# A change to a kernel

A Trainium2 kernel in Tile for eight cores. Each change is traced through the code before it is run; then its result is given, and at the end why.

## The inputs

From the reference program:

~~~python
kernel_name = 'mk_recurrent_d1_jaxref_r4_78e0d2'
~~~

The reference program's inputs, by name, type and shape, before any split over the cores:

~~~text
L0_attn_x: bfloat16 [8, 512, 512]
L0_attn_Wq: bfloat16 [512, 512]
L0_attn_Wk: bfloat16 [512, 512]
L0_attn_Wv: bfloat16 [512, 512]
L0_attn_Wo: bfloat16 [512, 512]
L0_attn_Wg1: bfloat16 [512, 32]
L0_attn_Wg2: bfloat16 [32, 512]
L0_attn_norm_weight: bfloat16 [512]
L0_ffn_gate_w: bfloat16 [16, 512]
L0_ffn_Wg: bfloat16 [16, 512, 128]
L0_ffn_Wu: bfloat16 [16, 512, 128]
L0_ffn_Wd: bfloat16 [16, 128, 512]
L0_ffn_sWg: bfloat16 [512, 128]
L0_ffn_sWu: bfloat16 [512, 128]
L0_ffn_sWd: bfloat16 [128, 512]
L0_ffn_shared_gate_w: bfloat16 [512, 1]
~~~

## The kernel

This version passes the check below. Lines that stand in the diff are not repeated here, as marked.

~~~python
from contextlib import ExitStack
import numpy as np
import ml_dtypes
import concourse.bass as bass
import concourse.tile as tile
from concourse import mybir
from concourse.libnrt import PhysicalAddress, logical_to_physical_core_id
from concourse.replica_groups import get_dma_mask_from_physical
BF = mybir.dt.bfloat16
F32 = mybir.dt.float32
ACT = mybir.ActivationFunctionType
ALU = mybir.AluOpType
D = 512
T = 512
H = 16
HD = 32
C = 128
# ... lines 18 to 23 stand in the diff
    bf = ml_dtypes.bfloat16
    slope = 2.0 ** (-8.0 * (np.arange(H) + 1.0) / H)
    half = HD // 2
    theta = 10000.0 ** (-2.0 * np.arange(half) / HD)
    ang = np.arange(T)[:, None] * theta[None, :]
    cos, sin = np.cos(ang), np.sin(ang)
    cos32 = np.concatenate([cos, cos], 1)
    sin32 = np.concatenate([-sin, sin], 1)
    p = np.arange(128)
    i = np.arange(C, dtype=np.float64)
    tab = {}
    tab["ident"] = np.eye(128)
    tab["ones"] = np.ones((128, 128))
# ... lines 37 to 42 stand in the diff
    tab["decq"] = np.stack([decq[4 * j + p // 32] for j in range(4)], 1).reshape(128, 4 * C)
    tab["deck"] = np.exp(-slope[None] * (C - 1.0 - i[:, None]))
    tab["mask"] = (p[:, None] // 32 == p[None] // 32).astype(np.float64)
    lam = np.exp(-slope * C)
    tab["lam"] = np.stack([lam[4 * j + p // 32] for j in range(4)], 1)
    diff = i[None, :] - i[:, None]
# ... lines 49 to 55 stand in the diff
            at += tab[k].shape[1]
        packs.append((np.concatenate([tab[k] for k in names], 1).astype(np.float32).astype(bf), off))
    return packs
def _rsqrt(nc, eng, pool, out, v, shape, steps):
# ... lines 60 to 73 stand in the diff
    x = ins["L0_attn_x"]
    packs = _tables()
    with ExitStack() as ctx:
        wp = ctx.enter_context(tc.tile_pool(name="wp", bufs=1))
        act = ctx.enter_context(tc.tile_pool(name="act", bufs=1))
        tmp = ctx.enter_context(tc.tile_pool(name="tmp", bufs=2))
        psA = ctx.enter_context(tc.tile_pool(name="psA", bufs=4, space=bass.MemoryType.PSUM))
        psM = ctx.enter_context(tc.tile_pool(name="psM", bufs=2, space=bass.MemoryType.PSUM))
        psC = ctx.enter_context(tc.tile_pool(name="psC", bufs=2, space=bass.MemoryType.PSUM))
        def bankA(shape, dt=F32):
            return psA.tile(shape, dt, name="A")
        def bankM(shape, dt=F32):
            return psM.tile(shape, dt, name="M")
        def bankC(shape, dt=F32):
            return psC.tile(shape, dt, name="C")
        xs = act.tile([128, NT, D], BF, name="xs")
        xv = x[0].rearrange("(c p) d -> p c d", p=128)
        const = {}
        def load_pack(i, eng):
            arr, off = packs[i]
            t = wp.tile(list(arr.shape), BF, name=f"pack{i}")
            eng.dma_start(out=t[:], in_=nc.inline_tensor(arr, name=f"ctab{i}")[:, :])
            for k, (a, n) in off.items():
                const[k] = t[:, a : a + n]
        def load_w(name, n):
# ... lines 99 to 110 stand in the diff
        nc.scalar.dma_start(out=gw16[:], in_=ins["L0_ffn_gate_w"][:, :])
        nc.sync.dma_start(out=xs[:, 2, :], in_=xv[:, 2, :])
# ... lines 113 to 147 stand in the diff
        rstd = act.tile([128, NT], F32, name="rstd")
        nmean = act.tile([128, NT], F32, name="nmean")
        xn = [tmp.tile([128, D], BF, name="xn", bufs=4) for _ in range(NT)]
        xT = act.tile([128, 4, T], BF, name="xT")
        xnT = act.tile([128, 4, T], BF, name="xnT")
        st = {}
        def stats(t):
            st[t] = tmp.tile([128, 6], F32, name="st", bufs=4)
            nc.vector.bn_stats(st[t][:], xs[:, t, :])
        def spread(ts):
            us = slice(ts[0], ts[-1] + 1)
            for t in ts:
                nc.vector.bn_aggr(mv[:, t, :], st[t][:])
            nc.scalar.activation(sd[:, us], mv[:, us, 1], ACT.Sqrt, bias=eps[:])
        def norm(ts):
            us = slice(ts[0], ts[-1] + 1)
            nc.vector.reciprocal(rstd[:, us], sd[:, us])
            for t in ts:
# ... lines 166 to 171 stand in the diff
            for c in range(4):
                nc.tensor.transpose(px[:, c, :], sv[:, c, :], ident)
            nc.scalar.copy(dst, px[:])
        kr = act.tile([128, NT, D], BF, name="kr")
        qr = {}
        qkT = act.tile([128, 2, 4, T], BF, name="qkT")
        qd = act.tile([128, 4, T], BF, name="qd")
        vs = act.tile([128, NT, D], BF, name="vs")
        vd = act.tile([128, 3, D], BF, name="vd")
        g1 = act.tile([HD, T], BF, name="g1")
        th = act.tile([128, NT, D], BF, name="th")
        qk = {}
        def proj(t, w):
            pp = bankA([128, D])
            for c in range(4):
                nc.tensor.matmul(pp[:], xnT[:, c, tsl[t]], w[:, c, :], start=c == 0, stop=c == 3)
            return pp
        def gate(t):
            pg = bankM([128, D])
            nc.tensor.matmul(pg[:], g1[:, tsl[t]], wg2[:], start=True, stop=True)
# ... lines 192 to 203 stand in the diff
            for a in range(2):
                nc.vector.tensor_mul(
                    t2[:, :, a, :], sv[:, :, 1 - a, :], sk[:, a, :].unsqueeze(1).to_broadcast([128, 2 * H, 16])
                )
            nc.vector.tensor_mul(t1, t1, cosb)
            qr[t] = tmp.tile([128, D], BF, name="qr")
            for a, dst in ((0, qr[t][:]), (1, kr[:, t, :])):
                hh = slice(a * H, a * H + H)
                nc.vector.tensor_add(
                    dst,
                    t1[:, hh].rearrange("p h d -> p (h d)"),
                    t2[:, hh].rearrange("p h a d -> p (h a d)"),
                )
        def qk_T(t):
            pT = bankC([128, 2, 4, 128], BF)
            for a in range(2):
                for j in range(4):
# ... lines 221 to 233 stand in the diff
                )
        gwT = act.tile([128, 4, E + 1], BF, name="gwT")
        csum = act.tile([128, E + 1], F32, name="csum")
# ... lines 237 to 249 stand in the diff
            transpose_x(xn[t][:], xnT[:, :, tsl[t]], bankC)
        def logits():
            pl = bankC([128, NT, 32])
            for t in range(NT):
                for c in range(4):
                    nc.tensor.matmul(pl[:, t, : E + 1], xT[:, c, tsl[t]], gwT[:, c, :], start=c == 0, stop=c == 3)
            for t in range(NT):
# ... lines 257 to 263 stand in the diff
                nc.vector.max_index(i8[:, t, :], m8[:, t, :], L[:, t, :E])
        ctx.enter_context(
            tc.manual_schedule(
                engines={mybir.EngineType.PE, mybir.EngineType.Activation, mybir.EngineType.DVE}
            )
        )
        nc.scalar.activation(sd[:, 0:1], eps[:], ACT.Sqrt)
        raw_T(0)
        stats(0)
        spread([0])
        stats(1)
        norm([0])
        raw_T(1)
        norm_T(0)
        pt = bankC([128, 4, E], BF)
        gv = gw16[:].rearrange("e (p c) -> e c p", c=4)
        for c in range(4):
            nc.tensor.transpose(pt[:, c, :], gv[:, c, :], ident[:E, :E])
        stats(2)
        stats(3)
        spread([1, 2, 3])
# ... lines 285 to 408 stand in the diff
            pT = bankC([128, 4, 128], BF)
            for b in range(4):
                nc.tensor.transpose(pT[:, b, :], hs[t][:, b].rearrange("p k g -> p (k g)"), ident)
            hT[t] = tmp.tile([128, 4, 128], BF, name="hT")
            nc.scalar.copy(hT[t][:], pT[:])
        def flip_shared(t):
            pT = bankC([128, 128], BF)
            nc.tensor.transpose(pT[:], hsh[t][:], ident)
            hshT[t] = tmp.tile([128, 128], BF, name="hshT")
            nc.scalar.copy(hshT[t][:], pT[:])
        def down(t):
            def go():
                parts = 2 if t == NT - 1 else 1
                n = D // parts
                for i in range(parts):
                    cols = slice(i * n, (i + 1) * n)
                    acc = bankC([128, n])
                    for b in range(4):
                        nc.tensor.matmul_sparse(
                            acc[:], hT[t][:, b, :], tagd[:, t, :], ed[:, :, b, cols], start=b == 0, stop=False
                        )
                    nc.tensor.matmul(acc[:], hshT[t][:], swd[:, cols], start=False, stop=True)
                    gs[t, i] = tmp.tile([128, n], BF, name="gs")
                    nc.scalar.activation(gs[t, i][:], acc[:], ACT.Silu)
# ... lines 433 to 457 stand in the diff
                    units.pop(0)()
        S = act.tile([128, 3, 4, 128], BF, name="S")
        dT = const["dT"].rearrange("p (h j t) -> p h j t", h=4, j=4)
        maskb = const["mask"].unsqueeze(1).to_broadcast([128, 4, 128])
        lamb = const["lam"].unsqueeze(2).to_broadcast([128, 4, 128])
        def state(c):
            pS = bankC([128, 4, 128])
            for j in range(4):
                js = slice(j * 128, (j + 1) * 128)
                nc.tensor.matmul(pS[:, j, :], kr[:, c, js], vd[:, c, js], start=True, stop=True)
# ... lines 468 to 480 stand in the diff
                    hp = slice(32 * h, 32 * h + 32)
                    nc.tensor.matmul(
                        psc[h][:, j, :], qkT[hp, 1, j, tsl[c]], qkT[hp, 0, j, tsl[c]], start=True, stop=True
                    )
            sc[c] = tmp.tile([128, 4, 4, C], BF, name="sc")
# ... lines 486 to 494 stand in the diff
                if c > 0:
                    nc.tensor.matmul(
                        po[:, j * 128 : (j + 1) * 128],
                        qd[:, j, tsl[c]],
                        S[:, c - 1, j, :],
                        start=True,
                        stop=True,
                        skip_group_check=True,
                    )
                for h in range(4):
                    hs_ = slice((4 * j + h) * HD, (4 * j + h + 1) * HD)
                    nc.tensor.matmul(
# ... lines 507 to 525 stand in the diff
            for j in range(4):
                nc.tensor.transpose(pT[:, j, :], ov[:, j * 128 : (j + 1) * 128], ident)
            oT[c] = tmp.tile([128, 4, 128], BF, name="oT")
            nc.scalar.copy(oT[c][:], pT[:])
        def wout(c):
            pw = bankC([128, D])
            for j in range(4):
                nc.tensor.matmul(pw[:], oT[c][:, j, :], wo[:, j, :], start=j == 0, stop=j == 3)
            nc.scalar.copy(th[:, c, :], pw[:])
            done.add(("att", c))
            if ("moe", c, 0) in done:
                final(c, 0, slice(0, D))
        ov = out.rearrange("b (c p) d -> p b c d", p=128)
        with tc.collective(replica_groups=[list(range(8))], shared_outs=[recv[:]], sems=NT + 1) as cc:
            sent = []
            def final(t, i, cols):
                if ("moe", t, i) not in done or ("att", t) not in done:
                    return
                g, n = gs[t, i], len(sent)
                nc.vector.tensor_mul(g[:], g[:], th[:, t, cols])
                nc.vector.tensor_add(xs[:, t, cols], g[:], xs[:, t, cols])
                for arm in tc.SwitchCoreId([mybir.EngineType.Pool], n=128):
                    rank = arm.logical % 8
                    dst = logical_to_physical_core_id(arm.logical - rank, arm.node_id_4, trn_type="TRN2")
                    pa = PhysicalAddress.from_phys(dst)
                    mask = get_dma_mask_from_physical(arm.pa.phys, dst)
                    if rank:
                        cc.remote_dma(
                            recv[:, rank - 1, t, cols],
                            xs[:, t, cols],
                            remote_sem=cc.sems[n],
                            pid=pa.pnc,
                            routing_id=pa.rid,
                            dma_engine_mask=mask,
                        )
                    else:
                        if not sent:
                            cc.wait_entry_barrier(synchronizes=[recv[:, 0, 0, :]])
                        cc.wait_inc(cc.sems[n], 3 * 16 + 4 * 8, acquire=[recv[:, :, t, cols]])
                sent.append(t)
                for arm in tc.SwitchCoreId([mybir.EngineType.SP], n=128):
# ... lines 567 to 591 stand in the diff
~~~

## The check

Each version is built for the chip and then run in the instruction-level simulator with its race detector on. The run must end, and the outputs must be finite and agree with the reference within bounds. A version can fail by a data race, a semaphore race, a deadlock, NaN or inf, wrong values, a read of memory that it has not written, or a refusal by the build. The simulator fills memory that was never written with NaN and refuses most reads of bytes that still belong to an earlier tile. Tile gives a tile its slot at its first write; tiles of one tag take their slots in the order in which the code first writes them, while other ready work may be reordered; a deadlock over slots is found when the kernel is built.

## Change 1, to the kernel above

~~~diff
--- before.py
+++ after.py
@@ -18,6 +18,7 @@
 NT = 4
 E = 16
 F = 128
+SL = 11
 def input_shard_spec():
     return {"L0_attn_x": (("core_a", "core_b", "hbm"), None, None)}
 def _tables():
@@ -37,6 +38,11 @@
     nib = np.zeros((128, 32))
     nib[p, (127 - p) // 4] = 16.0 ** ((127 - p) % 4)
     tab["nib"] = nib
+    tab["utri"] = (p[:, None] < p[None]).astype(np.float64)
+    tab["iota"] = np.tile(np.arange(128.0), (128, 1))
+    tab["thr"] = np.tile(128.0 * np.arange(8), (128, 1))
+    tab["tri"] = np.tile((np.arange(4)[None] < np.arange(4)[:, None]).astype(np.float64).reshape(1, 16), (128, 1))
+    tab["tok"] = p[:, None] + 128.0 * (np.arange(16)[None] // 4 % 2)
     tab["cos"] = cos32.reshape(NT, C, HD).transpose(1, 0, 2).reshape(C, NT * HD)
     tab["sin"] = sin32.reshape(NT, C, HD).transpose(1, 0, 2).reshape(C, NT * HD)
     decq = np.exp(-slope[:, None] * (i[None] + 1.0))
@@ -49,7 +55,7 @@
     dt = np.where(diff[None] >= 0, np.exp(-slope[:, None, None] * np.maximum(diff, 0)[None]), 0.0)
     tab["dT"] = dt.reshape(4, 4, C, C).transpose(2, 1, 0, 3).reshape(C, H * C)
     packs = []
-    for names in (["ident", "ones", "nib"], ["cos", "sin", "decq", "deck", "mask", "lam"], ["dT"]):
+    for names in (["ident"], ["ones", "nib", "utri", "iota", "thr", "tri", "tok"], ["cos", "sin", "decq", "deck", "mask", "lam"], ["dT"]):
         off, at = {}, 0
         for k in names:
             off[k] = (at, tab[k].shape[1])
@@ -60,14 +66,12 @@
     I32 = mybir.dt.int32
     y = pool.tile(shape, F32, name="rsy")
     a = pool.tile(shape, F32, name="rsa")
-    nc.vector.tensor_scalar(y[:].bitcast(I32), v.bitcast(I32), 1, None, ALU.arith_shift_right)
-    nc.vector.tensor_scalar(y[:].bitcast(I32), y[:].bitcast(I32), -1, 0x5F3759DF, ALU.mult, ALU.add)
+    yield eng.tensor_scalar(y[:].bitcast(I32), v.bitcast(I32), 1, None, ALU.arith_shift_right)
+    yield eng.tensor_scalar(y[:].bitcast(I32), y[:].bitcast(I32), -1, 0x5F3759DF, ALU.mult, ALU.add)
     for k in range(steps):
-        o = out if k == steps - 1 else y[:]
-        eng.tensor_mul(a[:], y[:], y[:])
-        eng.tensor_mul(a[:], a[:], v)
-        eng.tensor_scalar(a[:], a[:], -0.5, 1.5, ALU.mult, ALU.add)
-        eng.tensor_mul(o, a[:], y[:])
+        yield eng.tensor_mul(a[:], y[:], y[:])
+        yield eng.scalar_tensor_tensor(a[:], a[:], -0.5, v, ALU.mult, ALU.mult)
+        yield eng.scalar_tensor_tensor(out if k == steps - 1 else y[:], a[:], 1.5, y[:], ALU.add, ALU.mult)
 def kernel(tc, ins, outs):
     nc = tc.nc
     out = outs[0]
@@ -99,12 +103,15 @@
             t = wp.tile([128, 4, n], BF, name=name)
             nc.sync.dma_start(out=t[:], in_=ins[name][:, :].rearrange("(p c) n -> p c n", c=4))
             return t
-        xq = act.tile([128, 4, 4, T], BF, name="xq")
         eps = act.tile([128, 1], F32, name="eps")
         sd = act.tile([128, NT], F32, name="sd")
+        ex = act.tile([128, NT, 5, 4], BF, name="ex")
         nc.vector.memset(eps[:], 1e-5)
+        nc.gpsimd.memset(ex[:], 0.0)
         gw16 = wp.tile([E, D], BF, name="gw16")
         sgw = wp.tile([128, 4], BF, name="sgw")
+        qtag = wp.tile([128, 1], F32, name="qtag")
+        qtag_np = (17476.0 * (np.arange(128) // 32)).astype(np.float32).reshape(128, 1)
         nc.sync.dma_start(out=xs[:, 0, :], in_=xv[:, 0, :])
         load_pack(0, nc.scalar)
         nc.sync.dma_start(out=xs[:, 1, :], in_=xv[:, 1, :])
@@ -113,35 +120,38 @@
         nc.scalar.dma_start(out=xs[:, 3, :], in_=xv[:, 3, :])
         wq = load_w("L0_attn_Wq", D)
         nc.gpsimd.dma_start(out=sgw[:], in_=ins["L0_ffn_shared_gate_w"].rearrange("(p c) o -> p (c o)", c=4))
-        nc.gpsimd.memset(xq[:], 0.0)
+        load_pack(1, nc.scalar)
+        nc.gpsimd.dma_start(out=qtag[:], in_=nc.inline_tensor(qtag_np, name="qtagc")[:, :])
         wk = load_w("L0_attn_Wk", D)
-        load_pack(1, nc.sync)
         wv = load_w("L0_attn_Wv", D)
+        load_pack(2, nc.sync)
         wg1 = load_w("L0_attn_Wg1", HD)
         wg2 = wp.tile([HD, D], BF, name="wg2")
         nc.sync.dma_start(out=wg2[:], in_=ins["L0_attn_Wg2"][:, :])
-        eg = wp.tile([128, 4, 4, 4, F], BF, name="eg")
-        eu = wp.tile([128, 4, 4, 4, F], BF, name="eu")
-        ed = wp.tile([128, 4, 4, D], BF, name="ed")
-        def load_e(dst, name):
-            for j in range(4):
-                src = ins[name][4 * j : 4 * j + 4].rearrange("r (q g c) f -> g r q (c f)", q=4, c=4)
-                nc.sync.dma_start(out=dst[32 * j : 32 * j + 32].rearrange("g r q c f -> g r q (c f)"), in_=src)
-        load_e(eg, "L0_ffn_Wg")
-        load_pack(2, nc.sync)
+        eg = wp.tile([128, E, 4, F], BF, name="eg")
+        eu = wp.tile([128, E, 4, F], BF, name="eu")
+        for e in range(0, E, 2):
+            for dst, name in ((eg, "L0_ffn_Wg"), (eu, "L0_ffn_Wu")):
+                nc.sync.dma_start(
+                    out=dst[:, e : e + 2].rearrange("p e c f -> p e (c f)"),
+                    in_=ins[name][e : e + 2].rearrange("e (p c) f -> p e (c f)", c=4),
+                )
+        load_pack(3, nc.sync)
+        nw = wp.tile([128, 4], BF, name="nw")
+        nc.sync.dma_start(out=nw[:], in_=ins["L0_attn_norm_weight"].rearrange("(j p) -> p j", p=128))
         wo = wp.tile([128, 4, D], BF, name="wo")
         nc.sync.dma_start(out=wo[:], in_=ins["L0_attn_Wo"][:, :].rearrange("(j p) n -> p j n", p=128))
-        nw = wp.tile([128, 4], BF, name="nw")
-        nc.sync.dma_start(out=nw[:], in_=ins["L0_attn_norm_weight"].rearrange("(j p) -> p j", p=128))
-        load_e(eu, "L0_ffn_Wu")
         sw = wp.tile([128, 4, 2, F], BF, name="sw")
         nc.sync.dma_start(out=sw[:, :, 0], in_=ins["L0_ffn_sWg"].rearrange("(p c) n -> p c n", c=4))
         nc.sync.dma_start(out=sw[:, :, 1], in_=ins["L0_ffn_sWu"].rearrange("(p c) n -> p c n", c=4))
         swd = wp.tile([F, D], BF, name="swd")
         nc.sync.dma_start(out=swd[:], in_=ins["L0_ffn_sWd"][:, :])
+        ed = wp.tile([128, 4, 4, D], BF, name="ed")
         for j in range(4):
             src = ins["L0_ffn_Wd"][4 * j : 4 * j + 4].rearrange("r (b g) d -> g r b d", g=32)
             nc.sync.dma_start(out=ed[32 * j : 32 * j + 32], in_=src)
+        xrow = [nc.dram_tensor(f"xrow{h}", [256, D], BF) for h in range(2)]
+        hrow = [nc.dram_tensor(f"hrow{h}", [SL * 128, F], BF) for h in range(2)]
         ident = const["ident"]
         tsl = [slice(t * 128, (t + 1) * 128) for t in range(NT)]
         mv = act.tile([128, NT, 2], F32, name="mv")
@@ -166,6 +176,7 @@
                 nc.vector.tensor_scalar(
                     xn[t][:], xs[:, t, :], mv[:, t, 0:1], rstd[:, t : t + 1], ALU.subtract, ALU.mult
                 )
+                nc.gpsimd.dma_start(out=xrow[t // 2][t % 2 * 128 : t % 2 * 128 + 128, :], in_=xn[t][:])
         def transpose_x(src, dst, bank):
             px = bank([128, 4, 128], BF)
             sv = src.rearrange("t (p c) -> t c p", c=4)
@@ -192,12 +203,12 @@
             nc.scalar.activation(th[:, t, :], pg[:], ACT.Tanh, scale=0.5)
         def proj_qk(t, a):
             if a == 0:
-                qk[t] = tmp.tile([128, 2, D], BF, name="qks")
+                qk[t] = tmp.tile([128, 2, D], BF, name="qks", bufs=4)
             nc.scalar.activation(qk[t][:, a, :], proj(t, (wq, wk)[a])[:], ACT.Silu)
         def rot(t):
             s = qk[t]
             t1 = s[:].rearrange("p q (h d) -> p (q h) d", d=HD)
-            t2 = tmp.tile([128, 2 * H, 2, 16], BF, name="t2")
+            t2 = tmp.tile([128, 2 * H, 2, 16], BF, name="t2", bufs=1)
             sv = s[:].rearrange("p q (h a d) -> p (q h) a d", a=2, d=16)
             cosb = const["cos"][:, t * HD : (t + 1) * HD].unsqueeze(1).to_broadcast([128, 2 * H, HD])
             sk = const["sin"][:, t * HD : (t + 1) * HD].rearrange("p (a d) -> p a d", a=2)
@@ -221,13 +232,13 @@
                     nc.tensor.transpose(pT[:, a, j, :], (qr[t][:], kr[:, t, :])[a][:, j * 128 : (j + 1) * 128], ident)
             nc.scalar.copy(qkT[:, :, :, tsl[t]], pT[:])
             if t > 0:
-                nc.gpsimd.tensor_mul(
+                nc.vector.tensor_mul(
                     qd[:, :, tsl[t]], qkT[:, 0, :, tsl[t]], const["decq"].rearrange("p (j t) -> p j t", j=4)
                 )
         def proj_v(t):
             nc.scalar.copy(vs[:, t, :], proj(t, wv)[:])
             if t < 3:
-                nc.gpsimd.tensor_mul(
+                nc.vector.tensor_mul(
                     vd[:, t, :].rearrange("p (h d) -> p h d", d=HD),
                     vs[:, t, :].rearrange("p (h d) -> p h d", d=HD),
                     const["deck"].unsqueeze(2).to_broadcast([128, H, HD]),
@@ -237,13 +248,173 @@
         L = act.tile([128, NT, E + 1], F32, name="L")
         m8 = act.tile([128, NT, 8], F32, name="m8")
         i8 = act.tile([128, NT, 8], mybir.dt.uint32, name="i8")
+        I32, U16 = mybir.dt.int32, mybir.dt.uint16
+        AX = mybir.AxisListType.X
         dv = act.tile([128, NT, 4], F32, name="dv")
         sm = act.tile([128, NT], F32, name="sm")
         cw = act.tile([128, NT, 5], F32, name="cw")
-        ef = act.tile([128, NT, 4], BF, name="ef")
-        R = act.tile([128, NT * 4, 32], BF, name="R")
-        tagk = act.tile([128, NT, 4, 32], mybir.dt.uint16, name="tagk")
-        tagd = act.tile([128, NT, 32], mybir.dt.uint16, name="tagd")
+        ef = act.tile([128, NT, 4], F32, name="ef")
+        gf = act.tile([128, NT, 4], F32, name="gf")
+        e4 = act.tile([128, NT, 4], F32, name="e4")
+        oh = act.tile([128, NT, 4, 4], BF, name="oh")
+        big = act.tile([128, 2, 4, 8], F32, name="big")
+        tgl = act.tile([128, 2, 4], F32, name="tgl")
+        prod = act.tile([128, 2, 4, 4], F32, name="prod")
+        bs = act.tile([128, 2, 4], F32, name="bs")
+        posg = act.tile([128, NT, 4], F32, name="posg")
+        sl = act.tile([128, NT, 4, 4], F32, name="sl")
+        slot = act.tile([128, NT, 4], I32, name="slot")
+        tli = act.tile([128, 16], I32, name="tli")
+        psi = act.tile([128, 16], I32, name="psi")
+        tlf = act.tile([128, 16], F32, name="tlf")
+        psf = act.tile([128, 16], F32, name="psf")
+        oht = act.tile([128, 16, SL], BF, name="oht")
+        info = act.tile([128, 16, 2, SL], BF, name="info")
+        ohp = xT[:].rearrange("p c (a m) -> p (c a) m", m=128)
+        gidx = act.tile([128, 2, SL], I32, name="gidx")
+        e4s = act.tile([128, 2, SL], BF, name="e4s")
+        R = act.tile([128, 2 * SL, 32], BF, name="R")
+        Rd = act.tile([128, 16, 32], BF, name="Rd")
+        ge = act.tile([1, 2, SL, 3], F32, name="ge")
+        gr = act.tile([1, 2, SL], F32, name="gr")
+        goff = act.tile([1, 2, SL], I32, name="goff")
+        tags = act.tile([128, 2 * SL, 32], U16, name="tags")
+        tagd = act.tile([128, NT, 32], U16, name="tagd")
+        xg = {}
+        def select():
+            nc.vector.tensor_copy(ef[:], i8[:, :, :4])
+            nc.vector.tensor_scalar(gf[:], ef[:], 4.0, None, ALU.is_ge)
+            nc.vector.scalar_tensor_tensor(gf[:], ef[:], 8.0, gf[:], ALU.is_ge, ALU.add)
+            nc.vector.scalar_tensor_tensor(gf[:], ef[:], 12.0, gf[:], ALU.is_ge, ALU.add)
+            nc.vector.tensor_tensor(
+                oh[:],
+                gf[:].unsqueeze(3).to_broadcast([128, NT, 4, 4]),
+                const["iota"][:, :4].unsqueeze(1).unsqueeze(1).to_broadcast([128, NT, 4, 4]),
+                ALU.is_equal,
+            )
+            for k in range(4):
+                nc.vector.tensor_add(ex[:, :, k + 1, :], ex[:, :, k, :], oh[:, :, k, :])
+            pcnt = bankC([128, 24])
+            for t in range(NT):
+                o = pcnt[:, 4 * t : 4 * t + 4]
+                nc.tensor.matmul(o, const["utri"], ex[:, t, 4, :], start=True, stop=t % 2 == 0)
+                if t % 2:
+                    nc.tensor.matmul(o, const["ones"], ex[:, t - 1, 4, :], start=False, stop=True)
+            for h in range(2):
+                for u in range(2):
+                    nc.tensor.matmul(
+                        pcnt[:, 16 + 4 * h : 20 + 4 * h], const["ones"], ex[:, 2 * h + u, 4, :], start=u == 0, stop=u == 1
+                    )
+            nc.vector.tensor_tensor(
+                big[:].rearrange("p h g m -> p (h g) m"),
+                pcnt[:, 16:24].unsqueeze(2).to_broadcast([128, 8, 8]),
+                const["thr"].unsqueeze(1).to_broadcast([128, 8, 8]),
+                ALU.is_gt,
+            )
+            nc.vector.tensor_reduce(tgl[:], big[:], AX, ALU.add)
+            nc.vector.tensor_mul(
+                prod[:],
+                tgl[:].unsqueeze(2).to_broadcast([128, 2, 4, 4]),
+                const["tri"].rearrange("p (g h) -> p g h", g=4).unsqueeze(1).to_broadcast([128, 2, 4, 4]),
+            )
+            nc.vector.tensor_reduce(bs[:], prod[:], AX, ALU.add)
+            for h in range(2):
+                nc.vector.scalar_tensor_tensor(
+                    posg[:, 2 * h : 2 * h + 2, :],
+                    bs[:, h, :].unsqueeze(1).to_broadcast([128, 2, 4]),
+                    128.0,
+                    pcnt[:, 8 * h : 8 * h + 8].rearrange("p (u g) -> p u g", u=2),
+                    ALU.mult,
+                    ALU.add,
+                )
+            nc.vector.tensor_add(sl[:], ex[:, :, :4, :], posg[:].unsqueeze(2).to_broadcast([128, NT, 4, 4]))
+            nc.vector.tensor_mul(sl[:], sl[:], oh[:])
+            with nc.allow_low_precision("slot numbers are small integers"):
+                nc.vector.tensor_reduce(slot[:], sl[:], AX, ALU.add)
+            sf = slot[:].rearrange("p t k -> p (t k)")
+            nc.vector.tensor_scalar(psi[:], sf, 127, None, ALU.bitwise_and)
+            nc.vector.tensor_scalar(tli[:], sf, 7, None, ALU.arith_shift_right)
+            nc.vector.tensor_copy(psf[:], psi[:])
+            nc.vector.tensor_copy(tlf[:], tli[:])
+            nc.vector.scalar_tensor_tensor(e4[:], gf[:], -4.0, ef[:], ALU.mult, ALU.add)
+        def invert():
+            nc.vector.tensor_tensor(
+                oht[:],
+                tlf[:].unsqueeze(2).to_broadcast([128, 16, SL]),
+                const["iota"][:, :SL].unsqueeze(1).to_broadcast([128, 16, SL]),
+                ALU.is_equal,
+            )
+            for b, w in ((0, const["tok"]), (1, e4[:].rearrange("p t k -> p (t k)"))):
+                nc.vector.tensor_mul(info[:, :, b, :], oht[:], w.unsqueeze(2).to_broadcast([128, 16, SL]))
+            pinv = bankC([128, 2, 2, SL])
+            for a in range(16):
+                nc.vector.tensor_scalar(ohp[:, a, :], const["iota"], psf[:, a : a + 1], None, ALU.is_equal)
+                nc.tensor.matmul(pinv[:, a // 8], ohp[:, a, :], info[:, a], start=a % 8 == 0, stop=a % 8 == 7)
+                if a % 8 == 7:
+                    h = a // 8
+                    nc.vector.tensor_copy(gidx[:, h, :], pinv[:, h, 0, :])
+                    nc.vector.tensor_copy(e4s[:, h, :], pinv[:, h, 1, :])
+                    for i in range(SL):
+                        n = h * SL + i
+                        xg[n] = tmp.tile([128, D], BF, name="xgr", bufs=10)
+                        nc.gpsimd.indirect_dma_start(
+                            out=xg[n][:],
+                            out_offset=None,
+                            in_=xrow[h][:, :],
+                            in_offset=bass.IndirectOffsetOnAxis(ap=gidx[:, h, i : i + 1], axis=0),
+                        )
+        def tag_rows():
+            nc.vector.tensor_mul(
+                R[:],
+                const["nib"].unsqueeze(1).to_broadcast([128, 2 * SL, 32]),
+                e4s[:].rearrange("p h i -> p (h i)").unsqueeze(2).to_broadcast([128, 2 * SL, 32]),
+            )
+            nc.vector.tensor_mul(
+                Rd[:],
+                const["nib"].unsqueeze(1).to_broadcast([128, 16, 32]),
+                ef[:].rearrange("p t k -> p (t k)").unsqueeze(2).to_broadcast([128, 16, 32]),
+            )
+            nc.vector.tensor_tensor(
+                ge[:],
+                const["iota"][0:1, :SL].unsqueeze(1).unsqueeze(3).to_broadcast([1, 2, SL, 3]),
+                bs[0:1, :, 1:4].unsqueeze(2).to_broadcast([1, 2, SL, 3]),
+                ALU.is_ge,
+            )
+            nc.vector.tensor_reduce(gr[:], ge[:], AX, ALU.add)
+            nc.vector.tensor_scalar(goff[:], gr[:], 4.0, None, ALU.mult)
+        def tag_cols():
+            for h in range(2):
+                hs_ = slice(h * SL, h * SL + SL)
+                pt = bankC([128, SL, 32])
+                nc.tensor.matmul(
+                    pt[:].rearrange("p a i -> p (a i)"),
+                    const["ones"],
+                    R[:, hs_].rearrange("p a i -> p (a i)"),
+                    start=True,
+                    stop=True,
+                )
+                nc.vector.tensor_scalar(tags[:, hs_], pt[:], qtag[:], None, ALU.add)
+            pr = bankC([128, NT, 4, 32])
+            nc.tensor.matmul(
+                pr[:].rearrange("p t k i -> p (t k i)"),
+                const["ones"],
+                Rd[:].rearrange("p a i -> p (a i)"),
+                start=True,
+                stop=True,
+            )
+            for k in range(4):
+                kp = slice(32 * k, 32 * k + 32)
+                nc.vector.tensor_copy(tagd[kp], pr[kp, :, k, :])
+        def weights():
+            nc.vector.tensor_sub(dv[:], m8[:, :, :4], m8[:, :, 0:1].to_broadcast([128, NT, 4]))
+            nc.vector.tensor_mul(dv[:], dv[:], rstd[:].unsqueeze(2).to_broadcast([128, NT, 4]))
+            nc.vector.tensor_mul(cw[:, :, 4], L[:, :, E], rstd[:])
+            nc.scalar.activation(dv[:], dv[:], ACT.Exp)
+            nc.scalar.activation(cw[:, :, 4], cw[:, :, 4], ACT.Tanh, scale=0.5)
+            nc.vector.tensor_scalar(cw[:, :, 4], cw[:, :, 4], 0.5, 0.5, ALU.mult, ALU.add)
+            nc.vector.tensor_reduce(sm[:], dv[:], AX, ALU.add)
+            nc.vector.reciprocal(sm[:], sm[:])
+            nc.vector.tensor_mul(cw[:, :, :4], dv[:], sm[:].unsqueeze(2).to_broadcast([128, NT, 4]))
         def raw_T(t):
             transpose_x(xs[:, t, :], xT[:, :, tsl[t]], bankA)
         def norm_T(t):
@@ -257,7 +428,6 @@
                 nc.vector.scalar_tensor_tensor(
                     L[:, t, :], csum[:], nmean[:, t : t + 1], pl[:, t, : E + 1], ALU.mult, ALU.add
                 )
-            nc.vector.tensor_mul(L[:], L[:], rstd[:].unsqueeze(2).to_broadcast([128, NT, E + 1]))
             for t in range(NT):
                 nc.vector.max(m8[:, t, :], L[:, t, :E])
             for t in range(NT):
@@ -285,124 +455,115 @@
         raw_T(2)
         raw_T(3)
         norm([1, 2, 3])
+        nc.vector.tensor_scalar(nmean[:], mv[:, :, 0], -1.0, None, ALU.mult)
         proj_qk(0, 0)
         norm_T(1)
-        proj_qk(0, 1)
-        norm_T(2)
         nc.vector.tensor_copy(gwT[:, :, :E], pt[:])
         nc.vector.tensor_copy(gwT[:, :, E : E + 1], sgw[:].unsqueeze(2))
         pc = bankC([128, E + 1])
         for c in range(4):
             nc.tensor.matmul(pc[:], const["ones"], gwT[:, c, :], start=c == 0, stop=c == 3)
         nc.vector.tensor_copy(csum[:], pc[:])
-        nc.vector.tensor_scalar(nmean[:], mv[:, :, 0], -1.0, None, ALU.mult)
+        proj_qk(0, 1)
+        logits()
+        norm_T(2)
         proj_qk(1, 0)
         proj_qk(1, 1)
+        norm_T(3)
+        proj_qk(2, 0)
+        select()
+        proj_qk(2, 1)
+        proj_v(0)
+        proj_v(1)
+        invert()
         rot(0)
-        norm_T(3)
-        for q in range(4):
-            qp = slice(32 * q, 32 * q + 32)
-            nc.gpsimd.tensor_copy(xq[qp, q, :, :], xnT[qp, :, :])
-        proj_qk(2, 0)
-        proj_qk(2, 1)
+        proj_qk(3, 0)
+        proj_qk(3, 1)
+        tag_rows()
         rot(1)
         qk_T(0)
-        proj_qk(3, 0)
-        proj_qk(3, 1)
-        logits()
-        rot(2)
-        qk_T(1)
-        rot(3)
         pg1 = bankM([HD, T])
         for c in range(4):
             nc.tensor.matmul(pg1[:], wg1[:, c, :], xnT[:, c, :], start=c == 0, stop=c == 3)
         nc.scalar.copy(g1[:], pg1[:])
-        proj_v(0)
-        nc.vector.tensor_copy(ef[:], i8[:, :, :4])
-        nc.vector.tensor_mul(
-            R[:],
-            const["nib"].unsqueeze(1).to_broadcast([128, NT * 4, 32]),
-            ef[:].rearrange("p t k -> p (t k)").unsqueeze(2).to_broadcast([128, NT * 4, 32]),
-        )
-        qk_T(2)
-        proj_v(1)
+        proj_v(2)
+        tag_cols()
+        rot(2)
+        qk_T(1)
         gate(0)
         gate(1)
-        proj_v(2)
-        qk_T(3)
-        pr = bankC([128, NT, 4, 32])
-        nc.tensor.matmul(
-            pr[:].rearrange("p t k i -> p (t k i)"),
-            const["ones"],
-            R[:].rearrange("p a i -> p (a i)"),
-            start=True,
-            stop=True,
-        )
-        nc.vector.tensor_copy(tagk[:], pr[:])
-        for k in range(4):
-            kp = slice(32 * k, 32 * k + 32)
-            nc.vector.tensor_copy(tagd[kp], tagk[kp, :, k, :])
-        nc.vector.tensor_sub(dv[:], m8[:, :, :4], m8[:, :, 0:1].to_broadcast([128, NT, 4]))
         proj_v(3)
+        rot(3)
+        qk_T(2)
         gate(2)
         gate(3)
+        qk_T(3)
+        weights()
         nwf = act.tile([128, 4], F32, name="nwf")
         nc.vector.tensor_copy(nwf[:], nw[:])
         for j in range(4):
-            nc.vector.tensor_scalar(wo[:, j, :], wo[:, j, :], nwf[:, j : j + 1], None, ALU.mult)
-        nc.scalar.activation(dv[:], dv[:], ACT.Exp)
-        nc.scalar.activation(cw[:, :, 4], L[:, :, E], ACT.Tanh, scale=0.5)
-        nc.vector.tensor_scalar(cw[:, :, 4], cw[:, :, 4], 0.5, 0.5, ALU.mult, ALU.add)
-        nc.vector.tensor_reduce(sm[:], dv[:], mybir.AxisListType.X, ALU.add)
-        nc.vector.reciprocal(sm[:], sm[:])
-        nc.vector.tensor_mul(cw[:, :, :4], dv[:], sm[:].unsqueeze(2).to_broadcast([128, NT, 4]))
+            nc.scalar.mul(wo[:, j, :], wo[:, j, :], nwf[:, j : j + 1])
         recv = act.tile([128, 7, NT, D], BF, name="recv")
         hs = {}
-        hsh = {}
-        units = []
+        hsh, hg, xgT = {}, {}, {}
+        gs, hT, hshT = {}, {}, {}
         done = set()
-        live = {}
-        gs, hT, hshT = {}, {}, {}
-        def half(t, k, w):
-            def go():
-                if w == 0 and k == 0:
-                    hs[t] = tmp.tile([128, 4, 4, 32], BF, name="hs")
-                lone = t == NT - 1 and k > 1 and w == 1
-                if k % 2 == 0 or lone:
-                    live[w] = bankM([128, 2, F])
-                pm, n = live[w], 0
-                src, k0 = (eg, eu)[w], k - k % 2
-                for q in range(4):
-                    for c in range(4):
-                        nc.tensor.matmul_sparse(
-                            pm[:, k % 2, :],
-                            xq[:, q, c, tsl[t]],
-                            tagk[:, t, k, :],
-                            src[:, :, q, c, :],
-                            start=n == 0,
-                            stop=n == 15,
+        goffs = nc.values_load_multi_w_load_instructions(
+            goff[:].rearrange("p h i -> p (h i)"), engines=(mybir.EngineType.PE,), min_val=0, max_val=E - 4
+        )[1]
+        def slot_T(i):
+            px = bankC([128, 4, 128], BF)
+            sv = xg[i][:].rearrange("t (p c) -> t c p", c=4)
+            for c in range(4):
+                nc.tensor.transpose(px[:, c, :], sv[:, c, :], ident)
+            xgT[i] = tmp.tile([128, 4, 128], BF, name="xgT")
+            (nc.scalar.copy, nc.vector.tensor_copy)[i % 2](xgT[i][:], px[:])
+        def slot_unit(i):
+            h, l = divmod(i, SL)
+            if i == 0:
+                slot_T(0)
+            if i + 1 < 2 * SL:
+                slot_T(i + 1)
+            pm = bankM([128, 2, F])
+            for w, src in enumerate((eg, eu)):
+                for c in range(4):
+                    nc.tensor.matmul_sparse(
+                        pm[:, w, :],
+                        xgT[i][:, c, :],
+                        tags[:, i, :],
+                        src[:, bass.ds(goffs[i], 4), c, :],
+                        start=c == 0,
+                        stop=c == 3,
+                    )
+            sg = tmp.tile([128, F], BF, name="sg")
+            nc.scalar.activation(sg[:], pm[:, 0, :], ACT.Silu)
+            hr = tmp.tile([128, F], BF, name="hr", bufs=3)
+            nc.vector.tensor_mul(hr[:], pm[:, 1, :], sg[:])
+            nc.sync.dma_start(out=hrow[h][l * 128 : (l + 1) * 128, :], in_=hr[:])
+            if l == SL - 1:
+                for t in (2 * h, 2 * h + 1):
+                    hg[t] = tmp.tile([128, 4, F], BF, name="xn", bufs=4)
+                    for k in range(4):
+                        nc.gpsimd.indirect_dma_start(
+                            out=hg[t][:, k, :],
+                            out_offset=None,
+                            in_=hrow[h][:, :],
+                            in_offset=bass.IndirectOffsetOnAxis(ap=slot[:, t, k : k + 1], axis=0),
                         )
-                        n += 1
-                if k % 2 == 0 and not lone:
-                    return
-                if w == 0:
-                    live["sg"] = tmp.tile([128, 2, F], BF, name="sg")
-                    nc.scalar.activation(live["sg"][:], pm[:], ACT.Silu)
-                else:
-                    for i in (k % 2,) if lone else range(2):
-                        sv, pv = (a.rearrange("p (b g) -> p b g", g=32) for a in (live["sg"][:, i, :], pm[:, i, :]))
-                        nc.vector.scalar_tensor_tensor(
-                            hs[t][:, :, k0 + i, :], pv, cw[:, t, k0 + i : k0 + i + 1], sv, ALU.mult, ALU.mult
-                        )
-            return go
+        def weigh(t):
+            hs[t] = tmp.tile([128, 4, 4, 32], BF, name="hs")
+            for k in range(4):
+                nc.vector.tensor_scalar(
+                    hs[t][:, :, k, :], hg[t][:, k, :].rearrange("p (b g) -> p b g", g=32), cw[:, t, k : k + 1], None, ALU.mult
+                )
         def shared(t):
             def go():
-                pm = (bankC if t == NT - 1 else bankM)([128, 2, F])
+                pm = bankM([128, 2, F])
                 for c in range(4):
                     nc.tensor.matmul(pm[:], xnT[:, c, tsl[t]], sw[:, c], start=c == 0, stop=c == 3)
                 sg = tmp.tile([128, F], BF, name="sgs")
                 nc.scalar.activation(sg[:], pm[:, 0, :], ACT.Silu)
-                hsh[t] = tmp.tile([128, F], BF, name="hsh")
+                hsh[t] = tmp.tile([128, F], BF, name="hsh", bufs=4)
                 nc.vector.scalar_tensor_tensor(hsh[t][:], pm[:, 1, :], cw[:, t, 4:5], sg[:], ALU.mult, ALU.mult)
             return go
         def flip(t):
@@ -433,25 +594,7 @@
                     done.add(("moe", t, i))
                     final(t, i, cols)
             return go
-        def flips(t):
-            def go():
-                flip(t)
-                flip_shared(t)
-            return go
-        for t in range(NT):
-            last = t == NT - 1
-            own = [half(t, 0, 0), half(t, 1, 0), half(t, 0, 1), half(t, 1, 1)]
-            if t:
-                own.insert(1, flips(t - 1))
-                own.insert(3, down(t - 1))
-            if not last:
-                own.append(shared(t))
-            own += [half(t, 2, 0), half(t, 3, 0)]
-            if last:
-                own.append(shared(t))
-            own += [half(t, 2, 1), half(t, 3, 1)]
-            units += own
-        units += [flips(NT - 1), down(NT - 1)]
+        units = [lambda i=i: slot_unit(i) for i in range(2 * SL)]
         def fill(n):
             for _ in range(n):
                 if units:
@@ -468,13 +611,13 @@
             if c == 0:
                 nc.vector.tensor_mul(S[:, 0], pS[:], maskb)
             else:
-                a = tmp.tile([128, 4, 128], F32, name="sa", bufs=1)
-                b = tmp.tile([128, 4, 128], F32, name="sb", bufs=1)
-                nc.vector.tensor_mul(b[:], pS[:], maskb)
-                nc.gpsimd.tensor_mul(a[:], S[:, c - 1], lamb)
-                nc.vector.tensor_add(S[:, c], a[:], b[:])
+                a = tmp.tile([128, 4, 128], BF, name="sa", bufs=1)
+                nc.vector.tensor_mul(a[:], S[:, c - 1], lamb)
+                nc.vector.tensor_mul(S[:, c], pS[:], maskb)
+                nc.vector.tensor_add(S[:, c], S[:, c], a[:])
         sc, on, sq, oT = {}, {}, {}, {}
-        def scores(c):
+        def scores(c, steps=()):
+            steps = iter(steps)
             psc = [bankA([128, 4, C]) for _ in range(4)]
             for j in range(4):
                 for h in range(4):
@@ -486,9 +629,13 @@
             for h in range(4):
                 if h < 2:
                     nc.vector.tensor_mul(sc[c][:, h], psc[h][:], dT[:, h])
-                    continue
-                nc.scalar.copy(sc[c][:, h], psc[h][:])
-                (nc.vector, nc.gpsimd)[h - 2].tensor_mul(sc[c][:, h], sc[c][:, h], dT[:, h])
+                else:
+                    nc.scalar.copy(sc[c][:, h], psc[h][:])
+                    nc.vector.tensor_mul(sc[c][:, h], sc[c][:, h], dT[:, h])
+                for _ in range(3):
+                    next(steps, None)
+            for _ in steps:
+                pass
         def mix(c):
             po = bankC([128, D])
             for j in range(4):
@@ -507,19 +654,17 @@
                         po[:, hs_], sc[c][:, h, j, :], vs[:, c, hs_], start=c == 0, stop=True, skip_group_check=True
                     )
             on[c] = tmp.tile([128, D], BF, name="xg")
-            sq[c] = tmp.tile([128, D], BF, name="sq")
+            sq[c] = tmp.tile([128, D], BF, name="sq", bufs=1)
             nc.vector.scalar_tensor_tensor(on[c][:], th[:, c], 1.0, po[:], ALU.add, ALU.mult)
             nc.scalar.activation(sq[c][:], on[c][:], ACT.Square)
         def rms(c):
             v = tmp.tile([128, H], F32, name="ms")
             rr = tmp.tile([128, H], BF, name="rr")
-            nc.vector.tensor_reduce(
-                v[:], sq[c][:].rearrange("p (h d) -> p h d", d=HD), mybir.AxisListType.X, ALU.add
-            )
-            nc.vector.tensor_scalar(v[:], v[:], 1.0 / HD, 4e-6, ALU.mult, ALU.add)
-            _rsqrt(nc, nc.gpsimd, tmp, rr[:], v[:], [128, H], 2)
-            xg = on[c][:].rearrange("p (h d) -> p h d", d=HD)
-            nc.gpsimd.tensor_mul(xg, xg, rr[:].unsqueeze(2).to_broadcast([128, H, HD]))
+            yield nc.vector.tensor_reduce(v[:], sq[c][:].rearrange("p (h d) -> p h d", d=HD), AX, ALU.add)
+            yield nc.vector.tensor_scalar(v[:], v[:], 1.0 / HD, 4e-6, ALU.mult, ALU.add)
+            yield from _rsqrt(nc, nc.vector, tmp, rr[:], v[:], [128, H], 2)
+            xg_ = on[c][:].rearrange("p (h d) -> p h d", d=HD)
+            yield nc.vector.tensor_mul(xg_, xg_, rr[:].unsqueeze(2).to_broadcast([128, H, HD]))
         def flip_o(c):
             pT = bankC([128, 4, 128], BF)
             ov = on[c][:]
@@ -567,25 +712,30 @@
                     if arm.logical % 8 == 0:
                         nc.sync.dma_start(out=ov[:, 0, t, cols], in_=xs[:, t, cols])
                         nc.sync.dma_start(out=ov[:, 1:8, t, cols], in_=recv[:, :, t, cols])
+            def close(t):
+                weigh(t)
+                flip(t)
+                flip_shared(t)
+                down(t)()
             scores(0)
             fill(2)
             state(0)
             for c in range(NT):
                 mix(c)
-                fill(1)
+                fill(2)
                 if c < 3:
-                    scores(c + 1)
-                rms(c)
-                fill(2)
-                if 0 < c:
-                    flip_o(c - 1)
+                    scores(c + 1, rms(c))
+                else:
+                    for _ in rms(c):
+                        pass
                 if c < 2:
                     state(c + 1)
+                fill(2)
+                flip_o(c)
                 fill(1)
-                if 0 < c:
-                    wout(c - 1)
-            fill(2)
-            flip_o(3)
-            fill(1)
-            wout(3)
+                wout(c)
             fill(100)
+            for t in range(NT):
+                shared(t)()
+            for t in range(NT):
+                close(t)
~~~

### Trace

1. Hunks in order.
 - `SL = 11`; new tables `utri, iota, thr, tri, tok`; `ident` moves to its own pack, so packs are 0..3.
 - `_rsqrt` becomes a generator on `eng`.
 - `xq` goes; `ex` (Pool memset) and `qtag` arrive; `eg`/`eu` become `[128, E, 4, F]`; DRAM `xrow`, `hrow` are added.
 - `norm` stores `xn[t]` to `xrow`.
 - `qks` bufs 4, `t2` bufs 1; Pool multiplies move to DVE.
 - New `select`, `invert`, `tag_rows`, `tag_cols`, `weights`; `logits` loses its rstd scaling.
 - Main order is changed; `half` is replaced by `slot_T`/`slot_unit`/`weigh`; tags `xgr`, `xgT`, `hr`, and `xn` reused by `hg`.
 - `state` in BF; `scores` interleaves `rms`; the tail calls `shared` and `close`.

2. Tables in BF. `iota` ≤ 127, `tok` ≤ 255 and `thr` ≤ 896 = 7·128 are all exact in 8 significant bits. `tok` column a = 4t+k gives `128*(a//4 % 2)` = 128·(t%2), the row inside a 256-row `xrow[h]`. Pack 1 is loaded by `load_pack(1, nc.scalar)` before any use of `const["ones"]`, and pack 0 holds `ident`. All names resolve.

3. Does 11 tiles per half suffice? 256 tokens × 4 choices = 1024 entries in 4 groups, each padded to 128. The worst sum of ceilings is at most floor((1024 + 4·127)/128) = floor(11.97) = 11. Slots stay below 1408 = `SL * 128`, so the `hrow` gathers stay in bounds.

4. `select`. `utri[p,m] = p<m` as stationary gives the count of earlier tokens. For t=1 and t=3 the `ones` matmul adds tile t-1 with `start=False`. Could a later `start=True` in the same bank damage an earlier sum? The Trainium skill's PSUM page says it clears bits, not data, over the bank; each group here is finished before the next starts, so the sums survive. `pcnt[:, 16:24]` holds half totals; `tgl` sums `cnt > 128*m` for m 0..7, the ceiling. `prod` multiplies by h'<g, so `bs` is the first tile of each group. `posg` = 128·bs + rank, and `ex[:, :, :4, :]` adds same-token predecessors. `sl*oh` reduced over g gives one slot. The int32 output is wrapped in `allow_low_precision`. Each DVE op has at most one PSUM tensor input.

5. `ex[:, :, 0, :]` is read before any DVE write: who wrote it? `nc.gpsimd.memset(ex[:], 0.0)`. Closed.

6. `invert`. `ohp` is a view of `xT`: 4 × 4 × 128 = `[128, 16, 128]`. Is `xT` still needed? Its readers are in `logits()`, called earlier; the overwrite is a tracked WAR on the same tile. a=0: `start`; a=7: `stop`, then DVE reads `pinv[:, 0]`; a=8 starts `pinv[:, 1]` in the same bank, clearing only bits. PE writing beside DVE reading one bank is serialised by bank tracking. Every (position, tile) has at most one contributor, so `gidx` is exact; empty positions give token 0, which is legal.

7. `xgr` has 10 buffers and 22 gathers. Gather 10 needs `slot_T(0)` to have read `xg[0]`. Must Pool do anything after gather 10 for `slot_T(0)` to be reached? PE, ACT and DVE work in between no longer uses Pool: `qd`, `vd`, `sa`, scores and `_rsqrt` are all on `nc.vector`. Gather 20 waits on `slot_T(10)`, issued in unit 9; gather 21 on `slot_T(11)`, issued in unit 10. No cycle.

8. DRAM ordering. `xrow` is written by Pool DMAs and read by indirect DMAs; `hrow` is written by SP DMAs and read by Pool. The Trainium skill's DMA page says one queue does not order two DMAs, so the completion waits must come from Tile's dependency tracking of these plain `nc.dram_tensor` tensors. Both sides name the same tensor and Tile hooks each instruction's accesses; whether that covers DRAM outside a pool is not settled by the printed lines. This stays the main open risk. All 256 rows of `xrow` (t%2·128) and all 1408 of `hrow` (l = 0..10) are written.

9. Sparse tags. In the passing code, `xq` row quadrant q meets `src` partition 32j+g with expert 4j+r under tag 4j+r, so a tag's upper two bits choose the source quadrant and the lower two the entry. The new tag is e4 + 4q: 17476 = 0x4444, and q=3 gives 0xCCCC + 0x3333 = 65535, which fits U16. Each quadrant thus selects its own rows with entry e4. `xgT[p,c,t]` = x[t, 4p+c] matches `eg`'s `(p c)`. `R` values reach 3·4096 and `Rd` 15·4096, exact in BF; sums are fp32 in PSUM. `pt` is 352 columns and `pr` 512, each within a bank. `tagd` takes quadrant k from choice k, as `hs` rows `(k g)` require.

10. Group offset. `gr` counts `i >= bs[g]` for g=1..3, so `goff` is in {0,4,8,12}, within `max_val=E - 4`. An empty group has equal `bs`, and the last is chosen, which is correct. 22 PE registers are held, and `bass.ds(goffs[i], 4)` gives a dynamic moving operand of the old shape `[128, 4, F]`. The register budget is not printed; a moderate build risk.

11. Router scaling. Dropping `L*rstd` scales each token's logits by a positive factor, so the ranking holds; `weights` multiplies the differences and the gate column by `rstd`. Equivalent.

12. PSUM and tag order. `pt` (gate transpose) is read before `pc` needs its bank; `norm_T(1)` takes the bank of `norm_T(0)`. `tag_cols` needs three C banks: `pr` waits for the first `pt`, read by an earlier DVE op. `rot(2)` needs `qr[0]`, freed by `qk_T(0)`, which precedes. `xgT`: `slot_T(2)` comes in unit 1, after unit 0 used `xgT[0]`. `hg` in tag `xn` follows all four `xn` tiles, whose readers are done. No tile's release lies after the write that needs it.

13. `rms` steps: 2 + (2 + 3·2) + 1 = 11; `scores` pulls 12, then drains. Newton: (−0.5·y²·v + 1.5)·y, right. `sq` with bufs 1 is read by `rms(c)` before `mix(c+1)`.

14. Units: 2 + 4·5 = 22, so every slot runs before `close`. `hsh` has 4 buffers for four `shared` calls. `final` runs 3 + 2 = 5 times, matching `NT + 1` semaphores, since `att` is complete before `down`. `state` order: S[1] and S[2] are made in iterations 0 and 1, ahead of use.

15. Space: removing `xq` frees 16 KiB; `xgr` +10, `qks` +4, `xgT` +2, small tables about 5, less `t2`, `sb`, `sq` and half of `sa`. Net is near zero.

16. Weighing: no fault found in indices, slots, tags or accumulation. Open points are DRAM dependency tracking and the register-addressed sparse operand. The riskiest new access is the gather from `hrow`, ordered only through Tile's tracking of `in_=hrow[h][:, :]` against `out=hrow[h][...]`. The forecast is a pass.

Verdict before the run: it passes the check (chance of passing: 70 in 100).

### Result

The version passed the check.

## Why change 1 passed

A near version deadlocked:

~~~text
concourse.bass_interp.DeadlockException: Deadlock detected!
Tile qks_372 (needed by I-378, InstActivation from kernel.py::207) is waiting for a slot of tag 'qks' (without tag= or offset=, a tile's tag is its name) of pool 'tmp' (bufs=2); all of that tag's slots are held by qks_291, qks_353.
If the tiles on a line above must be live at the same time, raise bufs= for their tag or give some of them another tag.
Core 0, ins I-418, InstActivation from kernel.py::207 deadlocked waiting for instruction I-378, InstActivation from kernel.py::207 to start in instruction I-418
[cut]
~~~

From that version to this one:

~~~diff
--- before.py
+++ after.py
@@ -204,10 +204,10 @@
         def proj_qk(t, a):
             if a == 0:
-                qk[t] = tmp.tile([128, 2, D], BF, name="qks")
+                qk[t] = tmp.tile([128, 2, D], BF, name="qks", bufs=4)
             nc.scalar.activation(qk[t][:, a, :], proj(t, (wq, wk)[a])[:], ACT.Silu)
         def rot(t):
             s = qk[t]
             t1 = s[:].rearrange("p q (h d) -> p (q h) d", d=HD)
-            t2 = tmp.tile([128, 2 * H, 2, 16], BF, name="t2")
+            t2 = tmp.tile([128, 2 * H, 2, 16], BF, name="t2", bufs=1)
             sv = s[:].rearrange("p q (h a d) -> p (q h) a d", a=2, d=16)
             cosb = const["cos"][:, t * HD : (t + 1) * HD].unsqueeze(1).to_broadcast([128, 2 * H, HD])
~~~

The place that could most easily break is the `qks` tag. In the new order the third `qks` tile is first written by `proj_qk(2, 0)`, yet `rot(0)`, which frees the first, comes only after `select()`, `proj_qk(2, 1)`, `proj_v(0)`, `proj_v(1)` and `invert()`. PE, Activation and DVE are under `tc.manual_schedule`, so each keeps its written order.

With two slots, the Silu of `proj_qk(2, 0)` holds ACT. The `vs` copies of `proj_v` stand behind it on ACT. The `vd` multiplies, which this change puts on DVE, read `vs` and stand ahead of `rot(0)` on DVE. So `rot(0)` cannot run and the slot is never freed. The message shows this: `qks_372` waits with both slots held by `qks_291, qks_353`, likely tokens 0 and 1, and I-418, likely the Silu of `proj_qk(2, 1)`, waits behind I-378.

`bufs=4` gives the four tiles a slot each, so no Silu waits for a `qks` slot. `t2` with `bufs=1` is used only by in-order DVE work inside `rot`. In the kernel before the change `rot(0)` stood before `proj_qk(2, 0)`. The rule comes from the message and the code: a tile needs a free slot, and its release must not sit behind its waiter.

On a chip. No chip run of this version is shown, and a pass in the simulator leaves that open.

The trace in hindsight. The forecast was right, but the deciding tag was not tested: step 1 lists "`qks` bufs 4" step 15 counts its space, and of the SBUF tags step 12 examines `qr`, `xgT` and `xn` (for `hg`) only. Step 12 is false: "No tile's release lies after the write that needs it." `invert()` writes all 22 `xgr` tiles into 10 slots, so tiles 10 to 21 are written in the code before `slot_T(0)` frees the first. Step 7 has the real reason this is safe: the gathers wait on Pool, and the work that frees their slots needs nothing that stands behind them on Pool. The pass settles, for the simulator, the doubts of step 8 on DRAM ordering and step 10 on registers and the dynamic sparse operand. Step 9 inferred the tag's meaning from the passing code.

To carry over. When a reordering under `tc.manual_schedule` moves writes of a tag ahead of the readers that free it, count the live tiles against `bufs`, and follow each engine's order from the waiting write to the release.
